# A change to a kernel

A Trainium2 kernel in raw Bass. Each change is traced through the code before it is run; then its result is given, and at the end why.

## The inputs

From the reference program:

~~~python
kernel_name = 'mk_gnn_ffn_d1_gnn_r8_481e9d'
~~~

The reference program's inputs, by name, type and shape:

~~~text
x: float32 [12500, 256]
src: int32 [200000]
dst: int32 [200000]
edge_weight: float32 [200000]
L0_gnn_W1: float32 [256, 256]
L0_gnn_b1: float32 [256]
L0_gnn_W2: float32 [256, 256]
L0_gnn_b2: float32 [256]
L0_ffn_W1: float32 [256, 1024]
L0_ffn_b1: float32 [1024]
L0_ffn_Wg: float32 [1024, 8]
L0_ffn_bg: float32 [8]
L0_ffn_Wd: float32 [8, 1024, 256]
L0_ffn_bd: float32 [8, 256]
~~~

## The kernel

This version passes the check below. Parts that the changes do not touch are left out, as marked.

~~~python
import concourse.bass as bass
from concourse import mybir
from contextlib import ExitStack
P = 128
def bass_gnn_then_routed_ffn(
    nc: bass.Bass,
    x: bass.AP,
    src: bass.AP,
    dst: bass.AP,
    edge_weight: bass.AP,
    gnn_W1: bass.AP,
    gnn_b1: bass.AP,
    gnn_W2: bass.AP,
    gnn_b2: bass.AP,
    ffn_W1: bass.AP,
    ffn_b1: bass.AP,
    ffn_Wg: bass.AP,
    ffn_bg: bass.AP,
    ffn_Wd: bass.AP,
    ffn_bd: bass.AP,
    out: bass.AP,
):
    f32, i32, i16 = mybir.dt.float32, mybir.dt.int32, mybir.dt.int16
    ALU, ACT, AX = mybir.AluOpType, mybir.ActivationFunctionType, mybir.AxisListType
    N, C = x.shape
    E = dst.shape[0]
    HID = ffn_W1.shape[1]
    NX = ffn_Wg.shape[1]
    KC = C // P
    KH = HID // P
    T = 4
    GE = T * P
    W = 96
    SLOTS = 8
    HALF = SLOTS // 2
    ITERS = -(-E // (GE * SLOTS))
    NG = ITERS * SLOTS
    NH = NG // HALF
    NB = -(-N // P)
    LAST = N - (NB - 1) * P
    NPAD = NB * P
    LEAD = 3
    DEPTH = 5
    AGG = NPAD + W
    GCH = -(-NG // P)
    AHEAD = 4
    TBL = NG + AHEAD * HALF
    FULL_ROWS = E // GE
    LAST_EDGES = E - FULL_ROWS * GE
    BODY = (GCH - 1) * P
    TAILG = NG - BODY
    NT = NB + NX - 1
    QB = 4
    RING = 2 * QB
    LB = 7
    LV = 5
    PAY = HID + C
    FAR = float(NT * P)
    PG = P + NX
    PERB = 512 // PG
    FUSED = 2 * PERB
    EPS = 1e-5
    PACK = 14
    KWIN = (N - 1) // W
    LNT = 7
    LNR = LNT * P
    LNC = NB // LNT
    RAWI = LNC // 2 + 1
    LNSHORT = LNC * LNR - N
    assert NH - 1 + LEAD >= NB
    assert SLOTS == 2 * HALF and HALF == 4 and NB < 256 and NPAD < (1 << PACK)
    assert NB % (2 * LB) == 0 and C + (KH - FUSED) * P <= 512 and 0 < TAILG <= 32 and FULL_ROWS > BODY
    assert NB == LNC * LNT and LNC == 2 * (RAWI - 1) and RAWI % 2 == 0 and LNC == 14 and NT % RING == 1 and NH < P
    assert ITERS % 2 == 1 and ITERS > RAWI + 2
    xn_d = nc.dram_tensor("xn_scratch", [N, C], f32, kind="Internal").ap()
    h1_d = nc.dram_tensor("h1_scratch", [NPAD, C], f32, kind="Internal").ap()
    pay_d = nc.dram_tensor("pay_scratch", [NPAD, PAY], f32, kind="Internal").ap()
    ctx = ExitStack()
    with ctx:
        def sb(name, shape, dt=f32):
            return ctx.enter_context(nc.sbuf_tensor(name, shape, dt))
        def ps(name, shape):
            return ctx.enter_context(nc.psum_tensor(name, shape, f32))
        def sem(name):
            return ctx.enter_context(nc.semaphore(name))
# ... lines 86 to 91 left out
        S = sb("S", [P, HALF, T, W])
# ... lines 93 to 104 left out
        ident = sb("ident", [P, P])
# ... lines 106 to 109 left out
        stage = sb("stage", [P, KC, P])
# ... lines 111 to 113 left out
        HT = work[:, 0:HID].rearrange("p (k n) -> p k n", k=KH)
# ... lines 115 to 126 left out
        LG = sb("LG", [P, NB + DEPTH + 1, NX])
        lgflat = LG[:, :, :].rearrange("p b e -> p (b e)")
        lg0 = 0
        def of_logits(*shape):
            nonlocal lg0
            n = 1
            for d in shape:
                n *= d
            lg0 += n
            assert lg0 <= (NB + DEPTH + 1) * NX
            return lgflat[:, lg0 - n:lg0]
# ... lines 138 to 142 left out
        xstd, xrstd, xnmr = (of_logits(LNT) for _ in range(3))
        epsc = sb("epsc", [P, 1])
        prefer = sb("prefer", [P, NX])
        iota_p = sb("iota_p", [P, P])
        iota_w, tnum = iota_p[:, 0:W], iota_p[:, 0:NT]
        node = sb("node", [P, NB])
        lists = sb("lists", [P, 2, NT])
        ids = sb("ids", [P, RING], i32)
        etab = sb("etab", [1, NT], i32)
        flat = aggT[:, :, :].rearrange("p k n -> p (k n)")
        RW = GCH * GE
        def table(n, dt=f32):
            v = flat[:, n * RW:(n + 1) * RW]
            return (v if dt is f32 else v.bitcast(dt)).rearrange("p (c e) -> p c e", c=GCH)
        rdst_i, rsrc_i, rwgt, rdst, rsrc, rrel = table(0, i32), table(1, i32), table(2), table(3), table(4), table(5)
        def gvec(n, dt=f32):
            v = flat[:, 6 * RW + n * GCH:6 * RW + (n + 1) * GCH]
            return v if dt is f32 else v.bitcast(dt)
        def grow(n, dt=f32):
            v = work[0:1, n * GCH * P:(n + 1) * GCH * P]
            return v if dt is f32 else v.bitcast(dt)
        rflat = rows[:, :, :, :].rearrange("p s t c -> p (s t c)")
        def gate(n):
            return rflat[:, n * NB * NX:(n + 1) * NB * NX].rearrange("p (b e) -> p b e", e=NX)
        def per_node(n):
            return rflat[:, 7 * NB * NX + n * NB:7 * NB * NX + (n + 1) * NB]
        wdk = flat[:, 0:NX * KH * C].rearrange("p (k xc) -> p k xc", k=KH)
# ... lines 170 to 172 left out
        obuf = flat[:, o2:o2 + QB * C].rearrange("p (b c) -> p b c", b=QB)
        payx = flat[:, o2 + QB * C:o2 + QB * C + QB * PAY].rearrange("p (b f) -> p b f", b=QB)
        o3 = o2 + QB * C
        lane_is = flat[:, o3:o3 + 2 * LB * P].rearrange("p (s b n) -> p s b n", s=2, b=LB)
        o4 = o3 + 2 * LB * P
        in_tile = work[:, 0:2 * LB * NT].rearrange("p (s b n) -> p s b n", s=2, b=LB)
        tile_is = flat[:, o4:o4 + 4 * LB * NT].rearrange("p (s b v n) -> p s b v n", s=2, b=LB, v=2)
        HTx = work[:, 0:2 * HID].rearrange("p (b k n) -> p b k n", b=2, k=KH)
        assert max(o3 + QB * PAY, o4 + 4 * LB * NT) <= KC * AGG and 6 * RW + 8 * GCH <= KC * AGG
        assert 8 * GCH * P <= 16 * C and 7 * NB * NX + 16 * NB <= SLOTS * T * C
        pA = ps("pA", [P, 2, 512])
        pZ = ps("pZ", [P, 512])
        pT = ps("pT", [P, 512])
        pB = ps("pB", [P, 1024])
        pC = ps("pC", [P, 1024])
        pOV = pZ[:, C:C + KC * W]
        pROW = (pC[0:1, 0:NG], pT[0:1, 0:NG])
        pL = pT[:, 0:2 * NT]
        pF = pC[:, :].rearrange("p (b n) -> p b n", b=2)[:, :, 0:PERB * PG].rearrange("p b (c g) -> p b c g", g=PG)
        pLG = pZ[:, C + KC * W:C + KC * W + NX]
        def group_sum(u):
            at = u % 2 * C
            return pA[:, u // 2, at:at + KC * W]
        block = ctx.enter_context(nc.Block())
        s_held = {e.engine: sem(f"held_{n}") for n, e in
                  (("sync", nc.sync), ("pool", nc.gpsimd), ("dve", nc.vector), ("act", nc.scalar))}
        s_const = sem("constants_ready")
        NCONST = 10
# ... lines 201 to 264 left out
        s_gate = sem("dve_gate_step")
        s_dlog = sem("logits_less_max_ready")
        s_gexp = sem("gate_exp_ready")
        s_oh = sem("choice_ready")
        s_rank = sem("ranks_ready")
        s_in = sem("in_tile_ready")
        s_tile = sem("place_matrices_ready")
        s_tgate = sem("gate_matrices_ready")
        s_lmm = sem("list_products_done")
        s_wd = sem("expert_weights_loaded")
        s_et = sem("dve_expert_table_step")
        s_etr = sem("expert_table_ready")
        s_ids = sem("ids_staged")
        s_pg = [sem(f"payload_gathered_{i}") for i in range(QB)]
        s_eT = sem("expert_tile_transposed")
# ... lines 280 to 282 left out
        s_yb = sem("expert_output_biased")
        s_o = sem("output_tile_ready")
        s_out = [sem(f"output_scattered_{i}") for i in range(QB)]
        def need(eng, semaphore, value):
            if isinstance(value, int) and value < 1:
                return
            eng.wait_ge(semaphore, value)
        def hold(eng, semaphore, value):
            if isinstance(value, int) and value < 1:
                return
            eng.wait_ge(semaphore, value)
            if not isinstance(value, int):
                eng.sem_inc(s_held[eng.engine], 1)
        class Steps:
            def __init__(self, eng, semaphore):
                self.eng, self.sem, self.base, self.n = eng, semaphore, 0, 0
            def then(self, ins, own=False):
                self.n += 1
                ins.then_inc(self.sem, 1)
                (hold if own else need)(self.eng, self.sem, self.base + self.n)
        def within(value, low, high):
            return nc.s_assert_within(value, low, high, skip_runtime_bounds_check_because=
                                      "windows end at the group's largest dst, which is below the number of nodes")
        def runs(eng, count):
            yield 0
            with eng.Fori(1, count - 1) as i:
                yield i
            yield count - 1
        def block_of(j):
            return bass.ds(j * -P + (NB - 1) * P, P)
        def flows(k, j):
            return not isinstance(j, int) or j - k < NB
        def half_flags(eng, layer, h):
            v = eng.value_load(regs[0:1, bass.ds(h, 1), 0 if layer else 3], min_val=0, max_val=(1 << 17) - 1)
            return v >> 16, (v >> 8) & 255, v & 255
        def overflow_windows(eng, g):
            ws = eng.value_load(wins[0:1, bass.ds(g, 1), 0], min_val=0, max_val=NG * P)
            we = eng.value_load(wins[0:1, bass.ds(g, 1), 1], min_val=0, max_val=NG * P)
            return ws, we
        def ticks(eng, start, end, tick):
            with eng.If(start < end):
                with eng.Fori(start, end) as j:
                    tick(nc.s_assert_within(j, 0, NB - 1, skip_runtime_bounds_check_because=
                                            "the table's last end is the number of blocks"))
        @block.sync
        def _(sp):
            tables = ((rsrc_i, src, s_rows[0]), (rdst_i, dst, s_rows[1]), (rwgt, edge_weight, s_rows[2]))
            def body(to, frm, done):
                sp.dma_start(to[:, 0:GCH - 1, :],
                             frm[0:BODY * GE].rearrange("(c p e) -> p c e", p=P, e=GE)).then_inc(done, 16)
            def tail(to, frm, done):
                sp.dma_start(to[0:FULL_ROWS - BODY, GCH - 1, :],
                             frm[BODY * GE:FULL_ROWS * GE].rearrange("(p e) -> p e", e=GE)).then_inc(done, 16)
                sp.dma_start(to[FULL_ROWS - BODY:FULL_ROWS - BODY + 1, GCH - 1, 0:LAST_EDGES],
                             frm[FULL_ROWS * GE:E].rearrange("(a e) -> a e", a=1)).then_inc(done, 16)
# ... lines 338 to 364 left out
            def load_x(j):
                if isinstance(j, int) and j == 0:
                    sp.dma_start(xb[0:LAST, :], x[(NB - 1) * P:N, :]).then_inc(s_xb, 16)
                else:
                    sp.dma_start(xb, x[block_of(j), :]).then_inc(s_xb, 16)
            load_x(0)
            def blocks_io(j, load=None, x1_rows=True, hidden_rows=True):
                if x1_rows or load is not None:
                    sp.wait_ge(s_elu[1], j + 2)
                if load is not None:
                    load()
                if x1_rows:
                    sp.dma_start(pay_d[block_of(j - 1), HID:PAY], x1).then_inc(s_x1st, 16)
                    sp.wait_ge(s_x1st, 16 * j)
                sp.sem_inc(s_free[1], 1)
# ... lines 380 to 389 left out
                blocks_io(j, x1_rows=j == NB)
            sp.wait_ge(s_stage[1], NB + 1)
            for k in range(KH):
                sp.dma_start(wdk[:, k, :].rearrange("p (x c) -> p x c", x=NX),
                             ffn_Wd[:, k * P:(k + 1) * P, :].rearrange("x p c -> p x c")).then_inc(s_wd, 16)
            sp.dma_start(bd, ffn_bd.rearrange("x (a c) -> a (x c)", a=1).to_broadcast([P, NX * C])).then_inc(s_wd, 16)
            sp.wait_ge(s_out[0], 16 * (NT // QB + 1))
            for q in range(1, QB):
                sp.wait_ge(s_out[q], 16 * (NT // QB))
        @block.gpsimd
        def _(pool):
            pool.memset(rdst_i[0:TAILG, GCH - 1, :], N - 1).then_inc(s_rows_clear, 1)
            pool.memset(rsrc_i[0:TAILG, GCH - 1, :], 0).then_inc(s_rows_clear, 1)
            pool.memset(rwgt[0:TAILG, GCH - 1, :], 0.0).then_inc(s_rows_clear, 1)
            pool.memset(ones[:, :], 1.0).then_inc(s_const, 1)
            pool.memset(zeros[:, :, :], 0.0).then_inc(s_const, 1)
            pool.wait_ge(s_const, 2)
            pool.affine_select(out=ident[:, :], in_=ones[:, :], compare_op=ALU.is_equal, fill=0.0, base=0,
                               pattern=[[-1, P]], channel_multiplier=1).then_inc(s_const, 1)
# ... lines 409 to 412 left out
            for t in (tdst, twgt, tsrc):
                pool.memset(t[:, :, NG:TBL], 0.0).then_inc(s_tbl_clear, 1)
            for to, pattern, base, per_lane in ((woff, [[W, KWIN + 1]], 0, 0),
                                                (prefer, [[-1, NX]], NX, 0), (iota_p, [[1, P]], 0, 0),
# ... lines 417 to 419 left out
            def gathers(layer, source, i, par, half):
                for u in range(HALF):
                    s = half * HALF + u
                    if u == 0:
                        hold(pool, s_idx[layer], 2 * i + half + 1)
                    hold(pool, s_mm[layer], SLOTS * i + s + 1)
                    for t in range(T):
                        at = idx[:, 2 * par + half, u, t:t + 1]
                        pool.indirect_dma_start(rows[:, s, t, :], None, source,
                                                bass.IndirectOffsetOnAxis(at, 0))\
                            .then_inc(s_gath[layer][s], 16)
            def iteration(layer, source, i, par):
                for half in range(2):
                    gathers(layer, source, i, par, half)
            pool.wait_ge(s_tcopied, 3 * GCH)
            with pool.Fori(0, RAWI // 2) as q:
                for par in range(2):
                    iteration(0, x, 2 * q + par, par)
            gathers(0, x, RAWI, RAWI % 2, 0)
            pool.wait_ge(s_xst, 16 * LNC + 1)
            gathers(0, xn_d, RAWI, RAWI % 2, 1)
            iteration(0, xn_d, RAWI + 1, (RAWI + 1) % 2)
# ... lines 442 to 444 left out
            iteration(0, xn_d, ITERS - 1, (ITERS - 1) % 2)
            pool.wait_ge(s_h1st, 16 * NB)
            with pool.Fori(0, ITERS // 2) as q:
                for par in range(2):
                    iteration(1, h1_d, 2 * q + par, par)
            iteration(1, h1_d, ITERS - 1, (ITERS - 1) % 2)
            pool.wait_ge(s_payst, 16 * NB)
            pool.wait_ge(s_x1st, 16 * NB)
            def gather(t, q, r):
                hold(pool, s_ids, t + 1)
                pool.indirect_dma_start(payx[:, q, :], None, pay_d,
                                        bass.IndirectOffsetOnAxis(ids[:, r:r + 1], 0)).then_inc(s_pg[q], 16)
            def scatter(t, q, r):
                hold(pool, s_o, t + 3)
                pool.indirect_dma_start(out, bass.IndirectOffsetOnAxis(ids[:, r:r + 1], 0), obuf[:, q, :],
                                        None, bounds_check=N - 1, oob_is_err=False).then_inc(s_out[q], 16)
            for q in range(QB):
                gather(q, q, q)
            for i in runs(pool, NT // RING):
                for r in range(RING):
                    t = RING * i + r
                    scatter(t, r % QB, r)
                    if not isinstance(t, int) or t + QB < NT:
                        gather(t + QB, r % QB, (r + QB) % RING)
            scatter(NT - 1, 0, 0)
        @block.scalar
        def _(act):
            def copy_table(n):
                c = n % GCH
                cnt = P if c < GCH - 1 else TAILG
                act.wait_ge(s_tT, n + 1)
                at = NG - c * P - cnt
                act.activation((tsrc, twgt, tdst)[n // GCH][:, :, at:at + cnt],
                               pB[:, (n % 2) * 512:(n % 2 + 1) * 512].rearrange("p (t g) -> p t g", t=T)[:, :, 0:cnt],
                               ACT.Copy).then_inc(s_tcopied, 1)
            act.wait_ge(s_const, 2)
            act.activation(aggT[:, 1, :], zeros[:, 0, 0:1].to_broadcast([P, AGG]), ACT.Copy).then_inc(s_aggclear, 1)
            for n in range(3 * GCH):
                copy_table(n)
            act.wait_ge(s_const, NCONST)
            act.wait_ge(s_grow, 1)
            act.wait_ge(s_tcopied, 3 * GCH)
            act.activation(aggT[:, 0, :], zeros[:, 0, 0:1].to_broadcast([P, AGG]), ACT.Copy).then_inc(s_aggclear, 1)
            act.wait_ge(s_regs, 1)
            def stage_block(layer, j, h):
                act.wait_ge(s_add[layer], HALF * h + HALF)
                hold(act, s_z[layer], j + 1)
                act.activation(stage[:, :, :], aggT[:, :, block_of(j)],
                               ACT.Copy).then_inc(s_stage[layer], 1)
            def exponent(layer, j):
                act.wait_ge(s_zb[layer], j + 2)
                act.wait_ge(s_elu[layer], j + 1)
                act.activation(zneg[:, :], zb[:, :], ACT.Relu, scale=-1.0).then_inc(s_zneg[layer], 1)
                act.wait_ge(s_zneg[layer], j + 1)
                act.activation(zexp[:, :], zneg[:, :], ACT.Exp, scale=-1.0).then_inc(s_zexp[layer], 1)
            def tick1(j, h):
                if flows(0, j):
                    stage_block(0, j, h)
                exponent(0, j)
                if flows(0, j):
                    hold(act, s_stage[0], j + 2)
                    act.activation(aggT[:, :, block_of(j)], zeros[:, :, :], ACT.Copy).then_inc(s_blkclear, 1)
            def tick2(j, h):
                if flows(0, j):
                    stage_block(1, j, h)
                if flows(1, j):
                    exponent(1, j)
                if flows(2, j):
                    act.wait_ge(s_var2, j + 1)
                    act.wait_ge(s_xn2, j + 1)
                    act.activation(bstd[:, 0:1], bmv[:, 1:2], ACT.Sqrt, bias=epsc[:, :]).then_inc(s_std2, 1)
                act.wait_ge(s_hback, j + 2)
                act.wait_ge(s_payfree, j + 1)
                act.activation(payh[:, 0:FUSED * P].rearrange("p (b c n) -> p b c n", b=2, n=P), pF[:, :, :, 0:P],
                               ACT.Copy)
                act.activation(payh[:, FUSED * P:], pT[:, C:C + (KH - FUSED) * P], ACT.Copy).then_inc(s_payc, 1)
                if flows(4, j):
                    act.wait_ge(s_hb, j + 2)
                    act.wait_ge(s_log, j + 2)
                    act.activation(HT, hid, ACT.Gelu).then_inc(s_gelu, 1)
            for sm in (s_stage[0], s_zexp[0], s_stage[1], s_zexp[1], s_std2, s_gelu, s_payc):
                act.sem_inc(sm, 1)
            def chunk_rows(c):
                at = c * LNR - ((c + 3) >> 4) * LNSHORT - ((c + 2) >> 4) * LNR
                return bass.ds(at if isinstance(c, int) else nc.s_assert_within(
                    at, 0, N - LNR, skip_runtime_bounds_check_because="the last chunk ends at the last row"), LNR)
            def load_chunk(c, buf):
                act.dma_start(xc[buf], x[chunk_rows(c), :].rearrange("(p t) f -> p t f", t=LNT)).then_inc(s_xin, 16)
            def row_root(pair, s):
                act.wait_ge(s_var, pair + 1)
                act.activation(std[:, s:s + 2, :], mv[:, s:s + 2, :, 1], ACT.Sqrt, bias=epsc[:, :]).then_inc(s_std, 1)
            def row_normalise(pair, s):
                act.wait_ge(s_nmr, pair + 1)
                for n in range(2):
                    for t in range(T):
                        last = act.activation(rows[:, s + n, t, :], rows[:, s + n, t, :], ACT.Identity,
                                              bias=nmr[:, s + n, t:t + 1], scale=rstd[:, s + n, t:t + 1])
                    last.then_inc(s_na, 1)
            def chunk_root(c):
                act.wait_ge(s_xvar, c + 1)
                act.activation(xstd[:, :], xmv[:, :, 1], ACT.Sqrt, bias=epsc[:, :]).then_inc(s_xstd, 1)
            def chunk_normalise(c, buf):
                act.wait_ge(s_xnmr, c + 1)
                for t in range(LNT):
                    last = act.activation(xc[buf][:, t, :], xc[buf][:, t, :], ACT.Identity,
                                          bias=xnmr[:, t:t + 1], scale=xrstd[:, t:t + 1])
                last.then_inc(s_xna, 1)
            def chunk_store(c, buf):
                hold(act, s_xna, c + 1)
                act.dma_start(xn_d[chunk_rows(c), :].rearrange("(p t) f -> p t f", t=LNT), xc[buf])\
                   .then_inc(s_xst, 16)
# ... lines 556 to 583 left out
            for layer in range(2):
# ... lines 585 to 591 left out
                if layer == 0:
                    tick1(NB, None)
            for j in range(NB, NB + DEPTH):
                tick2(j, None)
            act.wait_ge(s_dlog, 1)
            act.activation(gate(1), gate(0), ACT.Exp).then_inc(s_gexp, 1)
            GATE, NUM = per_node(4), per_node(12)
            for c in range(NB // LB):
                n = c % 2
                need(act, s_lmm, c - 1)
                act.wait_ge(s_in, c + 1)
                for k in range(LB):
                    b = c * LB + k
                    if k >= LV:
                        act.activation(tile_is[:, n, k, 0, :], in_tile[:, n, k, :], ACT.Copy, scale=NUM[:, b:b + 1])
                    last = act.activation(tile_is[:, n, k, 1, :], in_tile[:, n, k, :], ACT.Copy, scale=GATE[:, b:b + 1])
                last.then_inc(s_tgate, 1)
            def copy_half(t, b2):
                act.wait_ge(s_eT, t + 1)
                act.wait_ge(s_y, t + 1)
                act.activation(HTx[:, b2, 0:KH // 2, :],
                               (pB, pC)[b2][:, 0:512].rearrange("p (k n) -> p k n", k=KH // 2),
                               ACT.Copy).then_inc(s_eTa, 1)
            with act.Fori(0, NT // 2) as i:
                for b2 in range(2):
# ... lines 617 to 619 left out
        def _(dve):
# ... lines 621 to 623 left out
            def stage_idx(layer, h, at):
                to = idx[:, bass.ds(at, 1), :, :].rearrange("p a g t -> p (a g) t")
                v.tensor_copy(to, tsrc[:, :, bass.ds(h * HALF, HALF)].rearrange("p t g -> p g t"))\
                 .then_inc(s_idx[layer], 1)
            def tables():
# ... lines 629 to 635 left out
                LO, HI, D, Q = gvec(0), gvec(1), gvec(2), gvec(3)
# ... lines 637 to 660 left out
            dve.wait_ge(s_const, 4)
            v.tensor_copy(identg[:, :, 0:P], ident[:, :].unsqueeze(1).to_broadcast([P, KH, P])).then_inc(s_const, 1)
            dve.wait_ge(s_grow, 1)
            LOr, HIr, NVf, INC, STA = grow(1, i32), grow(0), grow(2), grow(3), grow(4)
# ... lines 665 to 678 left out
            A, B, R = grow(5), grow(6), grow(7, i32)
            FL = grow(2)
            FLX = (grow(1), grow(2))
# ... lines 682 to 704 left out
            for word, ends, to in ((0, A1, 3), (1, A, 0)):
                F = FLX[word]
# ... lines 707 to 722 left out
            def build_S(layer, g, half):
                dve.wait_ge(s_mm[layer], g + (SLOTS - HALF + 1))
                for t in range(T):
                    last = v.tensor_scalar(S[:, half, t, :], iota_w[:, :], tdst[:, t, bass.ds(g, 1)],
                                           twgt[:, t, bass.ds(g, 1)], ALU.is_equal, ALU.mult)
                last.then_inc(s_S[layer], 1)
            def overflow(layer, g, base):
                ws, we = overflow_windows(dve, g)
                with dve.If(ws < we):
                    with dve.Fori(ws, we) as w:
                        k = within(w - ws + 1, 1, KWIN)
                        v.tensor_scalar(cur[:, :], tdst[:, :, bass.ds(g, 1)].rearrange("p t g -> p (t g)"),
                                        woff[:, bass.ds(k, 1)], None, ALU.subtract).then_inc(s_ovc[layer], 1)
                        dve.wait_ge(s_ovc[layer], w + 1)
                        for t in range(T):
# ... lines 738 to 746 left out
            def bases_of(h, u):
                pair = dve.value_load(regs[0:1, bass.ds(h, 1), 1 + u // 2], min_val=0,
                                      max_val=(1 << 2 * PACK) - 1)
                return [nc.s_assert_within(one, 0, N - 1, skip_runtime_bounds_check_because=
                                           "a dst is below the number of nodes")
                        for one in (pair & ((1 << PACK) - 1), pair >> PACK)]
            def wide_groups(layer, h):
                hold(dve, s_add[layer], HALF * h + HALF)
                for u in range(0, HALF, 2):
                    bases = bases_of(h, u)
                    for n in range(2):
                        overflow(layer, HALF * h + u + n, bases[n])
            def pair_ready(layer, h, u):
                bases = bases_of(h, u)
                dve.wait_ge(s_mm[layer], HALF * h + u + 2 + SLOTS)
                return bases
            def edges_group(layer, h, u, base):
                g = HALF * h + u
                hold(dve, s_add[layer], g + HALF)
                to = aggT[:, :, bass.ds(base, W)]
                v.tensor_tensor(to, to, group_sum(u).rearrange("p (k n) -> p k n", k=KC), ALU.add)\
                 .then_inc(s_add[layer], 1)
                build_S(layer, g + HALF, u)
            def row_statistics(pair, s, value):
                for n in range(2):
                    dve.wait_ge(s_gath[0][s + n], value)
                    for t in range(T):
                        last = v.bn_stats(stats[:, s + n, t, :], rows[:, s + n, t, :])
                last.then_inc(s_st, 1)
                hold(dve, s_st, pair + 1)
                for n in range(2):
                    for t in range(T):
                        last = v.bn_aggr(mv[:, s + n, t, :], stats[:, s + n, t, :])
                last.then_inc(s_var, 1)
            def row_scales(pair, s):
                dve.wait_ge(s_std, pair + 1)
                v.reciprocal(rstd[:, s:s + 2, :], std[:, s:s + 2, :]).then_inc(s_rstd, 1)
                dve.wait_ge(s_rstd, pair + 1)
                v.scalar_tensor_tensor(out=nmr[:, s:s + 2, :], in0=mv[:, s:s + 2, :, 0], scalar=-1.0,
                                       in1=rstd[:, s:s + 2, :], op0=ALU.mult, op1=ALU.mult).then_inc(s_nmr, 1)
            def chunk_statistics(c, buf):
                dve.wait_ge(s_xin, 16 * (c + 1))
                for t in range(LNT):
                    last = v.bn_stats(xstats[:, t, :], xc[buf][:, t, :])
                last.then_inc(s_xs, 1)
                hold(dve, s_xs, c + 1)
                for t in range(LNT):
                    last = v.bn_aggr(xmv[:, t, :], xstats[:, t, :])
                last.then_inc(s_xvar, 1)
            def chunk_scales(c):
                dve.wait_ge(s_xstd, c + 1)
                v.reciprocal(xrstd[:, :], xstd[:, :]).then_inc(s_xrstd, 1)
                dve.wait_ge(s_xrstd, c + 1)
                v.scalar_tensor_tensor(out=xnmr[:, :], in0=xmv[:, :, 0], scalar=-1.0, in1=xrstd[:, :],
                                       op0=ALU.mult, op1=ALU.mult).then_inc(s_xnmr, 1)
            def z_biased(layer, j):
                dve.wait_ge(s_z[layer], j + 1)
                dve.wait_ge(s_zexp[layer], j + 1)
                dve.wait_ge(s_elu[layer], j + 1)
                v.tensor_tensor(zb[:, :], pZ[:, 0:C], brow[:, layer * C:(layer + 1) * C], ALU.add)\
                 .then_inc(s_zb[layer], 1)
            def elu(layer, j, to):
                dve.wait_ge(s_zexp[layer], j + 2)
                v.tensor_scalar(zexp[:, :], zexp[:, :], -1.0, None, ALU.add).then_inc(s_eln[layer], 1)
                if layer == 0:
                    dve.wait_ge(s_free[0], j + 1)
                dve.wait_ge(s_eln[layer], j + 1)
                return v.scalar_tensor_tensor(out=to, in0=zb[:, :], scalar=0.0, in1=zexp[:, :],
                                              op0=ALU.max, op1=ALU.add)
            def tick1(j):
                z_biased(0, j)
                elu(0, j, hout).then_inc(s_elu[0], 1)
            bc = Steps(dve, s_tick)
            def logits_before(j):
                dve.wait_ge(s_payc, j + 1)
                dve.wait_ge(s_log, j + 1)
                v.tensor_reduce(lgpart[:, 0, :], pF[:, :, :, P:PG].rearrange("p b c e -> p e b c"),
                                axis=AX.XY, op=ALU.add)
                v.tensor_tensor(lgpart[:, 1, :], pLG, brow[:, 2 * C:2 * C + NX], ALU.add).then_inc(s_lgp, 1)
                dve.wait_ge(s_lgp, j + 1)
                v.tensor_tensor(LG[:, bass.ds(j * -1 + (NB + DEPTH), 1), :].rearrange("p b e -> p (b e)"), lgpart[:, 0, :],
                                lgpart[:, 1, :], ALU.add).then_inc(s_lg, 1)
            def tick2(j):
                bc.base, bc.n = 3 * j, 0
                if flows(1, j):
                    z_biased(1, j)
                logits_before(j)
                if flows(3, j):
                    dve.wait_ge(s_xT, j + 1)
                    dve.wait_ge(s_hT, j + 1)
                    v.tensor_copy(xnT, pT[:, 0:C].rearrange("p (k n) -> p k n", k=KC)).then_inc(s_xTc, 1)
                if flows(4, j):
                    dve.wait_ge(s_hT, j + 1)
                    dve.wait_ge(s_gelu, j + 1)
                    v.tensor_tensor(hid, pB[:, :].rearrange("p (k n) -> p k n", k=KH),
                                    b1col[:, :].unsqueeze(2).to_broadcast([P, KH, P]), ALU.add).then_inc(s_hb, 1)
                if flows(1, j):
                    bc.then(elu(1, j, zb[:, :]))
                if flows(2, j):
                    dve.wait_ge(s_std2, j + 2)
                    bc.then(v.reciprocal(bstd[:, 1:2], bstd[:, 0:1]))
                    dve.wait_ge(s_xT, j + 1)
                    v.tensor_scalar(xn2, x1, bmv[:, 0:1], bstd[:, 1:2], ALU.subtract, ALU.mult).then_inc(s_xn2, 1)
                if flows(1, j):
                    dve.wait_ge(s_xb, 16 * (j + 1))
                    dve.wait_ge(s_free[1], j + 1)
                    dve.wait_ge(s_xn2, j + 2)
                    v.tensor_tensor(x1, zb[:, :], xb, ALU.add).then_inc(s_elu[1], 1)
                    dve.wait_ge(s_elu[1], j + 2)
                    bc.then(v.bn_stats(bstat[:, :], x1), own=True)
                    v.bn_aggr(bmv[:, :], bstat[:, :]).then_inc(s_var2, 1)
# ... lines 858 to 923 left out
            DL, EX, SC, OH, CNT, INC, PL = (gate(n) for n in range(7))
            MX, EM, SM, RS, GATE, SMX, VAL, AT, FARV, PLACE, TIL, LAN, NUM = (per_node(n) for n in range(13))
            PLi, TLi = (per_node(n).bitcast(i32) for n in (13, 14))
            def wide(a):
                return a.unsqueeze(2).to_broadcast([P, NB, NX])
            def across(a):
                return a.unsqueeze(1).to_broadcast([P, NB, NX])
# ... lines 931 to 937 left out
            gc.then(v.tensor_tensor(SC, SC, across(prefer[:, :]), ALU.mult))
            gc.then(v.tensor_reduce(SMX, SC, axis=AX.X, op=ALU.max))
            gc.then(v.tensor_tensor(SC, SC, wide(SMX), ALU.is_equal))
            v.tensor_tensor(OH, SC, wide(VAL), ALU.mult).then_inc(s_oh, 1)
            gc.then(v.tensor_reduce(SM, EX, axis=AX.X, op=ALU.add))
            gc.then(v.reciprocal(RS, SM))
            gc.then(v.tensor_tensor(GATE, EM, RS, ALU.mult))
            dve.wait_ge(s_rank, 1)
            HB = NB // 2
            for n in range(2):
                gc.then(v.tensor_copy(CNT[:, n * HB:(n + 1) * HB, :],
                                      pC[:, n * 512:n * 512 + HB * NX].rearrange("p (b e) -> p b e", e=NX)))
            for e in range(NX):
# ... lines 951 to 973 left out
            gc.then(v.scalar_tensor_tensor(out=LAN, in0=TIL, scalar=-float(P), in1=PLACE,
                                           op0=ALU.mult, op1=ALU.add))
            gc.then(v.tensor_scalar(NUM, node[:, :], -float(N), None, ALU.add))
            for c in range(NB // LB):
                n = c % 2
                need(dve, s_lmm, c - 1)
                need(dve, s_tgate, c - 1)
                def blocks(a, width, count=LB):
                    return a[:, c * LB:c * LB + count].unsqueeze(2).to_broadcast([P, count, width])
                v.tensor_tensor(in_tile[:, n, :, :], tnum[:, :].unsqueeze(1).to_broadcast([P, LB, NT]),
                                blocks(TIL, NT), ALU.is_equal).then_inc(s_in, 1)
                v.tensor_tensor(lane_is[:, n, :, :], iota_p[:, :].unsqueeze(1).to_broadcast([P, LB, P]),
                                blocks(LAN, P), ALU.is_equal)
                dve.wait_ge(s_in, c + 1)
                v.tensor_tensor(tile_is[:, n, 0:LV, 0, :], in_tile[:, n, 0:LV, :], blocks(NUM, NT, LV), ALU.mult)\
                 .then_inc(s_tile, 1)
            dve.wait_ge(s_lmm, NB // LB)
            et = Steps(dve, s_et)
            et.then(v.tensor_scalar(lists[:, 0, :], pL[:, 0:NT], float(N), None, ALU.add))
            et.then(v.tensor_copy(lists[:, 1, :], pL[:, NT:2 * NT]))
            def stage_ids(t, r):
                v.tensor_copy(ids[:, r:r + 1], lists[:, 0, bass.ds(t, 1)]).then_inc(s_ids, 1)
            for q in range(QB):
                stage_ids(q, q)
            starts = starts[0:1, :]
            ex, tmp = zneg[0:1, 0:NT], zneg[0:1, NT:2 * NT]
            et.then(v.memset(ex, 0.0))
            for e in range(1, NX):
                et.then(v.tensor_scalar(tmp, tnum[0:1, :], starts[:, e:e + 1], None, ALU.is_ge))
                et.then(v.tensor_tensor(ex, ex, tmp, ALU.add))
            v.tensor_scalar(etab[0:1, :], ex, float(C), None, ALU.mult).then_inc(s_etr, 1)
            dve.wait_ge(s_wd, 16 * (KH + 1))
            dve.wait_ge(s_etr, 1)
            def copy_half(t, b2):
                dve.wait_ge(s_eT, t + 1)
                v.tensor_copy(HTx[:, b2, KH // 2:KH, :],
                              (pB, pC)[b2][:, 512:1024].rearrange("p (k n) -> p k n", k=KH // 2)).then_inc(s_eTd, 1)
            def output(t, q):
                ec = dve.value_load(etab[0:1, bass.ds(t, 1)], min_val=0, max_val=(NX - 1) * C)
                dve.wait_ge(s_y, t + 3)
                v.tensor_tensor(obuf[:, q, :], pA[:, q % 2, 0:C], bd[:, bass.ds(ec, C)], ALU.add).then_inc(s_yb, 1)
                dve.wait_ge(s_yb, t + 1)
                v.scalar_tensor_tensor(out=obuf[:, q, :], in0=obuf[:, q, :], scalar=lists[:, 1, bass.ds(t, 1)],
                                       in1=payx[:, q, HID:PAY], op0=ALU.mult, op1=ALU.add).then_inc(s_o, 1)
            copy_half(0, 0)
            for i in runs(dve, NT // RING):
                for r in range(RING):
                    t, q = RING * i + r, r % QB
                    copy_half(t + 1, (r + 1) % 2)
                    need(dve, s_out[q], 16 * (2 * i + r // QB))
                    output(t, q)
                    if not isinstance(t, int) or t + QB < NT:
                        stage_ids(t + QB, (r + QB) % RING)
            dve.wait_ge(s_out[0], 16 * (NT // QB))
            output(NT - 1, 0)
        @block.tensor
        def _(pe):
            mm = nc.tensor.matmul
            for layer in range(2):
                pe.sem_inc(s_mm[layer], SLOTS)
            pe.wait_ge(s_const, 4)
            def transposed(n, rowtable, c):
                cnt = P if c < GCH - 1 else TAILG
                need(pe, s_tcopied, n - 1)
                for t in range(T):
                    at = (n % 2) * 512 + t * P
                    last = mm(pB[:, at:at + cnt], rowtable[0:cnt, c, t * P:(t + 1) * P],
                              flip[0:cnt, P - cnt:P], start=True, stop=True)
                last.then_inc(s_tT, 1)
# ... lines 1043 to 1065 left out
            def products(slot, Sx, to, semaphore):
                for k in range(KC):
                    for t in range(T):
                        last = mm(to[:, k * W:(k + 1) * W], rows[:, slot, t, k * P:(k + 1) * P], Sx[:, t, :],
                                  start=(t == 0), stop=(t == T - 1))
                last.then_inc(semaphore, 1)
            def z_part(layer, j):
                wg = (wg1, wg2)[layer]
                pe.wait_ge(s_stage[layer], j + 2)
                pe.wait_ge(s_zb[layer], j + 2)
                for k in range(KC):
                    last = mm(pZ[:, 0:C], stage[:, k, :], wg[:, k, :], start=(k == 0), stop=(k == KC - 1))
                last.then_inc(s_z[layer], 1)
            def tick1(j):
                z_part(0, j)
            def tick2(j):
                if flows(4, j - 1):
                    pe.wait_ge(s_gelu, j + 1)
                pe.wait_ge(s_payc, j + 1)
                pe.wait_ge(s_lg, j + 2)
                for m in range(FUSED):
                    mm(pF[:, m // PERB, m % PERB, :], HT[:, m, :], identg[:, m, :], start=True, stop=True)
                if flows(3, j):
                    pe.wait_ge(s_xTc, j + 2)
                for m in range(FUSED, KH):
                    at = C + (m - FUSED) * P
                    last = nc.tensor.transpose(pT[:, at:at + P], HT[:, m, :], ident[:, :])
                last.then_inc(s_hback, 1)
                if flows(1, j):
                    pe.wait_ge(s_zb[1], j + 2)
                for m in range(FUSED, KH):
                    last = mm(pLG, HT[:, m, :], identg[:, m, P:PG], start=(m == FUSED), stop=(m == KH - 1))
                last.then_inc(s_log, 1)
                if flows(3, j):
                    pe.wait_ge(s_hb, j + 2)
                    for m in range(KH):
                        for k in range(KC):
                            last = mm(pB[:, m * P:(m + 1) * P], w1[:, k, m * P:(m + 1) * P], xnT[:, k, :],
                                      start=(k == 0), stop=(k == KC - 1))
                    last.then_inc(s_hT, 1)
                if flows(0, j):
                    z_part(1, j)
                if flows(2, j):
                    pe.wait_ge(s_xn2, j + 2)
                    pe.wait_ge(s_payc, j + 2)
                    for k in range(KC):
                        last = nc.tensor.transpose(pT[:, k * P:(k + 1) * P], xn2[:, k * P:(k + 1) * P], ident[:, :])
                    last.then_inc(s_xT, 1)
            def rows_ready(layer, i, h, u, half, raw):
                if raw:
                    pe.wait_ge(s_na, HALF * h + u + 1)
                else:
                    pe.wait_ge(s_gath[layer][half * HALF + u], 16 * T * (i + 1))
# ... lines 1119 to 1155 left out
            HB = NB // 2
            for to, what in ((pB, upto), (pC, ones)):
                for n in range(2):
                    last = mm(to[:, n * 512:n * 512 + HB * NX], what[:, :],
                              gate(3)[:, n * HB:(n + 1) * HB, :].rearrange("p b e -> p (b e)"), start=True, stop=True)
            last.then_inc(s_rank, 1)
            pe.wait_ge(s_xTc, NB + 3)
            for i in runs(pe, NB // (2 * LB)):
                for n in range(2):
                    pe.wait_ge(s_tile, 2 * i + n + 1)
                    pe.wait_ge(s_tgate, 2 * i + n + 1)
                    for k in range(LB):
                        outer = isinstance(i, int)
                        last = mm(pL, lane_is[:, n, k, :], tile_is[:, n, k, :, :].rearrange("p v n -> p (v n)"),
                                  start=(outer and i == 0 and n == 0 and k == 0),
                                  stop=(outer and i > 0 and n == 1 and k == LB - 1))
                    last.then_inc(s_lmm, 1)
            pe.wait_ge(s_wd, 16 * (KH + 1))
            pe.wait_ge(s_etr, 1)
            def transpose_tile(i, q):
                pe.wait_ge(s_pg[q], 16 * (i + 1))
                for m in range(KH):
                    last = nc.tensor.transpose((pB, pC)[q % 2][:, m * P:(m + 1) * P],
                                               payx[:, q, m * P:(m + 1) * P], ident[:, :])
                last.then_inc(s_eT, 1)
            def expert(t, q):
                ec = pe.value_load(etab[0:1, bass.ds(t, 1)], min_val=0, max_val=(NX - 1) * C)
                pe.wait_ge(s_o, t + 1)
                pe.wait_ge(s_eTa, t + 1)
                pe.wait_ge(s_eTd, t + 1)
                for m in range(KH):
                    last = mm(pA[:, q % 2, 0:C], HTx[:, q % 2, m, :], wdk[:, m, bass.ds(ec, C)],
                              start=(m == 0), stop=(m == KH - 1))
                last.then_inc(s_y, 1)
# ... lines 1190 to 1195 left out
_INS = ['x', 'src', 'dst', 'edge_weight', 'L0_gnn_W1', 'L0_gnn_b1', 'L0_gnn_W2', 'L0_gnn_b2',
        'L0_ffn_W1', 'L0_ffn_b1', 'L0_ffn_Wg', 'L0_ffn_bg', 'L0_ffn_Wd', 'L0_ffn_bd']
def kernel(**inputs):
# ... lines 1199 to 1204 left out
    for name in _INS:
        a = _np.ascontiguousarray(inputs[name])
        arrays[f"in_{name}_dram"] = a
        args.append(nc.dram_tensor(f"in_{name}_dram", a.shape, _mybir.dt.from_np(a.dtype), kind="ExternalInput").ap())
    args.append(nc.dram_tensor("out_0_dram", inputs['x'].shape, _mybir.dt.float32, kind="ExternalOutput").ap())
# ... lines 1210 to 1214 left out
~~~

## The check

Each version is built for the chip and then run in the instruction-level simulator with its race detector on. The run must end, and the outputs must be finite and agree with the reference within bounds. A version can fail by a data race, a semaphore race, a deadlock, NaN or inf, wrong values, a read of memory that it has not written, or a refusal by the build. The simulator fills memory that was never written with NaN and refuses most reads of bytes that still belong to an earlier tile.

## Change 1, to the kernel above

~~~diff
--- before.py
+++ after.py
@@ -53,7 +53,6 @@
     QB = 4
     RING = 2 * QB
     LB = 7
-    LV = 5
     PAY = HID + C
     FAR = float(NT * P)
     PG = P + NX
@@ -74,6 +73,7 @@
     assert ITERS % 2 == 1 and ITERS > RAWI + 2
     xn_d = nc.dram_tensor("xn_scratch", [N, C], f32, kind="Internal").ap()
     h1_d = nc.dram_tensor("h1_scratch", [NPAD, C], f32, kind="Internal").ap()
+    gate_d = nc.dram_tensor("gate_scratch", [NB, P], f32, kind="Internal").ap()
     pay_d = nc.dram_tensor("pay_scratch", [NPAD, PAY], f32, kind="Internal").ap()
     ctx = ExitStack()
     with ctx:
@@ -146,7 +146,8 @@
         iota_p = sb("iota_p", [P, P])
         iota_w, tnum = iota_p[:, 0:W], iota_p[:, 0:NT]
         node = sb("node", [P, NB])
-        lists = sb("lists", [P, 2, NT])
+        lists = sb("lists", [P, NT])
+        gates = sb("gates", [P, QB])
         ids = sb("ids", [P, RING], i32)
         etab = sb("etab", [1, NT], i32)
         flat = aggT[:, :, :].rearrange("p k n -> p (k n)")
@@ -176,9 +177,9 @@
         lane_is = flat[:, o3:o3 + 2 * LB * P].rearrange("p (s b n) -> p s b n", s=2, b=LB)
         o4 = o3 + 2 * LB * P
         in_tile = work[:, 0:2 * LB * NT].rearrange("p (s b n) -> p s b n", s=2, b=LB)
-        tile_is = flat[:, o4:o4 + 4 * LB * NT].rearrange("p (s b v n) -> p s b v n", s=2, b=LB, v=2)
+        tile_is = flat[:, o4:o4 + 2 * LB * NT].rearrange("p (s b n) -> p s b n", s=2, b=LB)
         HTx = work[:, 0:2 * HID].rearrange("p (b k n) -> p b k n", b=2, k=KH)
-        assert max(o3 + QB * PAY, o4 + 4 * LB * NT) <= KC * AGG and 6 * RW + 8 * GCH <= KC * AGG
+        assert max(o3 + QB * PAY, o4 + 2 * LB * NT) <= KC * AGG and 6 * RW + 8 * GCH <= KC * AGG
         assert 8 * GCH * P <= 16 * C and 7 * NB * NX + 16 * NB <= SLOTS * T * C
         pA = ps("pA", [P, 2, 512])
         pZ = ps("pZ", [P, 512])
@@ -187,7 +188,8 @@
         pC = ps("pC", [P, 1024])
         pOV = pZ[:, C:C + KC * W]
         pROW = (pC[0:1, 0:NG], pT[0:1, 0:NG])
-        pL = pT[:, 0:2 * NT]
+        pL = pT[:, 0:NT]
+        pG = pZ[0:NB, 0:P]
         pF = pC[:, :].rearrange("p (b n) -> p b n", b=2)[:, :, 0:PERB * PG].rearrange("p b (c g) -> p b c g", g=PG)
         pLG = pZ[:, C + KC * W:C + KC * W + NX]
         def group_sum(u):
@@ -268,8 +270,13 @@
         s_oh = sem("choice_ready")
         s_rank = sem("ranks_ready")
         s_in = sem("in_tile_ready")
+        s_lane = sem("lane_matrices_ready")
         s_tile = sem("place_matrices_ready")
-        s_tgate = sem("gate_matrices_ready")
+        s_gfin = sem("gates_ready")
+        s_gT = sem("gates_transposed")
+        s_gTc = sem("gates_transpose_copied")
+        s_gst = sem("gates_stored")
+        s_gg = [sem(f"gates_gathered_{i}") for i in range(QB)]
         s_lmm = sem("list_products_done")
         s_wd = sem("expert_weights_loaded")
         s_et = sem("dve_expert_table_step")
@@ -393,6 +400,8 @@
                 sp.dma_start(wdk[:, k, :].rearrange("p (x c) -> p x c", x=NX),
                              ffn_Wd[:, k * P:(k + 1) * P, :].rearrange("x p c -> p x c")).then_inc(s_wd, 16)
             sp.dma_start(bd, ffn_bd.rearrange("x (a c) -> a (x c)", a=1).to_broadcast([P, NX * C])).then_inc(s_wd, 16)
+            sp.wait_ge(s_gTc, 1)
+            sp.dma_start(gate_d, stage[0:NB, 0, :]).then_inc(s_gst, 16)
             sp.wait_ge(s_out[0], 16 * (NT // QB + 1))
             for q in range(1, QB):
                 sp.wait_ge(s_out[q], 16 * (NT // QB))
@@ -454,18 +463,26 @@
                 hold(pool, s_ids, t + 1)
                 pool.indirect_dma_start(payx[:, q, :], None, pay_d,
                                         bass.IndirectOffsetOnAxis(ids[:, r:r + 1], 0)).then_inc(s_pg[q], 16)
+            def gather_gates(t, q, r):
+                hold(pool, s_o, t - QB + 3)
+                pool.indirect_dma_start(gates[:, q:q + 1], None, gate_d.rearrange("b (p a) -> (b p) a", a=1),
+                                        bass.IndirectOffsetOnAxis(ids[:, r:r + 1], 0)).then_inc(s_gg[q], 16)
             def scatter(t, q, r):
                 hold(pool, s_o, t + 3)
                 pool.indirect_dma_start(out, bass.IndirectOffsetOnAxis(ids[:, r:r + 1], 0), obuf[:, q, :],
                                         None, bounds_check=N - 1, oob_is_err=False).then_inc(s_out[q], 16)
             for q in range(QB):
                 gather(q, q, q)
+            pool.wait_ge(s_gst, 16)
+            for q in range(QB):
+                gather_gates(q, q, q)
             for i in runs(pool, NT // RING):
                 for r in range(RING):
                     t = RING * i + r
                     scatter(t, r % QB, r)
                     if not isinstance(t, int) or t + QB < NT:
                         gather(t + QB, r % QB, (r + QB) % RING)
+                        gather_gates(t + QB, r % QB, (r + QB) % RING)
             scatter(NT - 1, 0, 0)
         @block.scalar
         def _(act):
@@ -595,17 +612,18 @@
                 tick2(j, None)
             act.wait_ge(s_dlog, 1)
             act.activation(gate(1), gate(0), ACT.Exp).then_inc(s_gexp, 1)
-            GATE, NUM = per_node(4), per_node(12)
+            NUM = per_node(12)
             for c in range(NB // LB):
                 n = c % 2
                 need(act, s_lmm, c - 1)
                 act.wait_ge(s_in, c + 1)
                 for k in range(LB):
-                    b = c * LB + k
-                    if k >= LV:
-                        act.activation(tile_is[:, n, k, 0, :], in_tile[:, n, k, :], ACT.Copy, scale=NUM[:, b:b + 1])
-                    last = act.activation(tile_is[:, n, k, 1, :], in_tile[:, n, k, :], ACT.Copy, scale=GATE[:, b:b + 1])
-                last.then_inc(s_tgate, 1)
+                    last = act.activation(tile_is[:, n, k, :], in_tile[:, n, k, :], ACT.Copy,
+                                          scale=NUM[:, c * LB + k:c * LB + k + 1])
+                last.then_inc(s_tile, 1)
+                if c == 1:
+                    act.wait_ge(s_gT, 1)
+                    act.activation(stage[0:NB, 0, :], pG, ACT.Copy).then_inc(s_gTc, 1)
             def copy_half(t, b2):
                 act.wait_ge(s_eT, t + 1)
                 act.wait_ge(s_y, t + 1)
@@ -941,7 +959,7 @@
             v.tensor_tensor(OH, SC, wide(VAL), ALU.mult).then_inc(s_oh, 1)
             gc.then(v.tensor_reduce(SM, EX, axis=AX.X, op=ALU.add))
             gc.then(v.reciprocal(RS, SM))
-            gc.then(v.tensor_tensor(GATE, EM, RS, ALU.mult))
+            v.tensor_tensor(GATE, EM, RS, ALU.mult).then_inc(s_gfin, 1)
             dve.wait_ge(s_rank, 1)
             HB = NB // 2
             for n in range(2):
@@ -977,22 +995,18 @@
             for c in range(NB // LB):
                 n = c % 2
                 need(dve, s_lmm, c - 1)
-                need(dve, s_tgate, c - 1)
-                def blocks(a, width, count=LB):
-                    return a[:, c * LB:c * LB + count].unsqueeze(2).to_broadcast([P, count, width])
+                need(dve, s_tile, c - 1)
+                def blocks(a, width):
+                    return a[:, c * LB:c * LB + LB].unsqueeze(2).to_broadcast([P, LB, width])
                 v.tensor_tensor(in_tile[:, n, :, :], tnum[:, :].unsqueeze(1).to_broadcast([P, LB, NT]),
                                 blocks(TIL, NT), ALU.is_equal).then_inc(s_in, 1)
                 v.tensor_tensor(lane_is[:, n, :, :], iota_p[:, :].unsqueeze(1).to_broadcast([P, LB, P]),
-                                blocks(LAN, P), ALU.is_equal)
-                dve.wait_ge(s_in, c + 1)
-                v.tensor_tensor(tile_is[:, n, 0:LV, 0, :], in_tile[:, n, 0:LV, :], blocks(NUM, NT, LV), ALU.mult)\
-                 .then_inc(s_tile, 1)
+                                blocks(LAN, P), ALU.is_equal).then_inc(s_lane, 1)
             dve.wait_ge(s_lmm, NB // LB)
             et = Steps(dve, s_et)
-            et.then(v.tensor_scalar(lists[:, 0, :], pL[:, 0:NT], float(N), None, ALU.add))
-            et.then(v.tensor_copy(lists[:, 1, :], pL[:, NT:2 * NT]))
+            et.then(v.tensor_scalar(lists[:, :], pL, float(N), None, ALU.add))
             def stage_ids(t, r):
-                v.tensor_copy(ids[:, r:r + 1], lists[:, 0, bass.ds(t, 1)]).then_inc(s_ids, 1)
+                v.tensor_copy(ids[:, r:r + 1], lists[:, bass.ds(t, 1)]).then_inc(s_ids, 1)
             for q in range(QB):
                 stage_ids(q, q)
             starts = starts[0:1, :]
@@ -1008,12 +1022,13 @@
                 dve.wait_ge(s_eT, t + 1)
                 v.tensor_copy(HTx[:, b2, KH // 2:KH, :],
                               (pB, pC)[b2][:, 512:1024].rearrange("p (k n) -> p k n", k=KH // 2)).then_inc(s_eTd, 1)
-            def output(t, q):
+            def output(t, q, nth):
                 ec = dve.value_load(etab[0:1, bass.ds(t, 1)], min_val=0, max_val=(NX - 1) * C)
                 dve.wait_ge(s_y, t + 3)
                 v.tensor_tensor(obuf[:, q, :], pA[:, q % 2, 0:C], bd[:, bass.ds(ec, C)], ALU.add).then_inc(s_yb, 1)
+                dve.wait_ge(s_gg[q], 16 * nth)
                 dve.wait_ge(s_yb, t + 1)
-                v.scalar_tensor_tensor(out=obuf[:, q, :], in0=obuf[:, q, :], scalar=lists[:, 1, bass.ds(t, 1)],
+                v.scalar_tensor_tensor(out=obuf[:, q, :], in0=obuf[:, q, :], scalar=gates[:, q:q + 1],
                                        in1=payx[:, q, HID:PAY], op0=ALU.mult, op1=ALU.add).then_inc(s_o, 1)
             copy_half(0, 0)
             for i in runs(dve, NT // RING):
@@ -1021,11 +1036,11 @@
                     t, q = RING * i + r, r % QB
                     copy_half(t + 1, (r + 1) % 2)
                     need(dve, s_out[q], 16 * (2 * i + r // QB))
-                    output(t, q)
+                    output(t, q, 2 * i + r // QB + 1)
                     if not isinstance(t, int) or t + QB < NT:
                         stage_ids(t + QB, (r + QB) % RING)
             dve.wait_ge(s_out[0], 16 * (NT // QB))
-            output(NT - 1, 0)
+            output(NT - 1, 0, NT // QB + 1)
         @block.tensor
         def _(pe):
             mm = nc.tensor.matmul
@@ -1159,14 +1174,16 @@
                     last = mm(to[:, n * 512:n * 512 + HB * NX], what[:, :],
                               gate(3)[:, n * HB:(n + 1) * HB, :].rearrange("p b e -> p (b e)"), start=True, stop=True)
             last.then_inc(s_rank, 1)
+            pe.wait_ge(s_gfin, 1)
+            nc.tensor.transpose(pG, per_node(4), ident[:, :]).then_inc(s_gT, 1)
             pe.wait_ge(s_xTc, NB + 3)
             for i in runs(pe, NB // (2 * LB)):
                 for n in range(2):
                     pe.wait_ge(s_tile, 2 * i + n + 1)
-                    pe.wait_ge(s_tgate, 2 * i + n + 1)
+                    pe.wait_ge(s_lane, 2 * i + n + 1)
                     for k in range(LB):
                         outer = isinstance(i, int)
-                        last = mm(pL, lane_is[:, n, k, :], tile_is[:, n, k, :, :].rearrange("p v n -> p (v n)"),
+                        last = mm(pL, lane_is[:, n, k, :], tile_is[:, n, k, :],
                                   start=(outer and i == 0 and n == 0 and k == 0),
                                   stop=(outer and i > 0 and n == 1 and k == LB - 1))
                     last.then_inc(s_lmm, 1)
~~~

### Trace

**Step 1. Hunks in order.**
- LV removed. DRAM `gate_d` [NB, P] added.
- `lists` becomes [P, NT]; `gates` [P, QB] is new.
- `tile_is` loses its v axis; the space assert follows.
- `pL` shrinks to NT columns of pT; `pG = pZ[0:NB, 0:P]` is new.
- Semaphores: s_tgate goes; s_lane, s_gfin, s_gT, s_gTc, s_gst and four s_gg arrive.
- Sync: store `stage[0:NB, 0, :]` to `gate_d`.
- Pool: `gather_gates` at the start and inside the loop.
- Scalar: all of `tile_is`, plus a copy of `pG` to `stage` at c == 1.
- Vector: GATE signals s_gfin; the NUM product is removed; lane_is signals s_lane; `output` waits for s_gg and reads `gates`.
- Tensor: transpose of `per_node(4)`; s_lane replaces s_tgate; `pL` product is narrower.

**Step 2. Sizes.** NB == LNC*LNT with LNC == 14 and LNT = 7 gives NB = 98 and NPAD = 12544. `NT % RING == 1` with NT = 97 + NX makes NX a multiple of 8; NX = 8 gives NT = 105 and NT // RING = 13. `lists` loses 105 floats per partition and `gates` adds 4, so SBUF shrinks. The net semaphore growth is eight; the full count lies partly in omitted lines, and the Trainium skill gives 256.

**Step 3. Is the transpose legal, and is bank pZ free?** `nc.tensor.transpose(pG, per_node(4), ident[:, :])` takes fp32 [128, 98] from SBUF with a 128 by 128 identity and gives [98, 128], 512 bytes per partition, inside one bank. The Trainium skill's PSUM page warns that any two engines on one bank and quadrant collide. Earlier Vector reads of pZ are `z_biased` and `pLG` in `logits_before`; both precede GATE, since GATE is computed from the logits. `pe.wait_ge(s_gfin, 1)` therefore puts the transpose after them. Scalar reads pG only after s_gT. Later printed Tensor writes go to pT, pA, pB and pC. No printed access overlaps.

**Step 4. Does GATE reach the transpose whole?** `v.tensor_tensor(GATE, EM, RS, ALU.mult).then_inc(s_gfin, 1)` fires on completion, and RS was waited for by `gc.then`. The step count lives in `Steps.n`, so dropping one `then` lowers later waits and increments alike. No later printed Vector instruction reads GATE, so the missing own-wait costs nothing.

**Step 5. Is stage safe?** Its last Tensor reads are `z_part(1, j)`, earlier in Tensor's order than the transpose; matmuls complete in program order, so s_gT covers them. Scalar itself wrote `stage` before. Sync waits `s_gTc >= 1`, then stores; no one writes `stage` after that. Closed by `sp.wait_ge(s_gTc, 1)`.

**Step 6. The place matrices.** Take c = 0: Vector writes in_tile[0] and signals s_in = 1, then lane_is with s_lane = 1. Scalar waits s_in >= 1, writes seven slices and signals s_tile = 1. NUM is ready because `gc.then` waited for it before the first s_in. Tensor waits s_tile >= 1 and s_lane >= 1, one semaphore for each producer.
For c = 2, Vector needs s_lmm >= 1 and s_tile >= 1: products of c = 0 are done (lane_is free) and Scalar has read in_tile[0]. Scalar needs s_lmm >= 1 before rewriting tile_is[0]. For c = 13 the thresholds are 12, matching buffer 1 of c = 11. The removed `dve.wait_ge(s_in, c + 1)` guarded only the removed product. Every tile_is slice has a writer, because the `k >= LV` condition is gone.

**Step 7. Can the new waits form a cycle?** Scalar stops at c == 1 for s_gT after raising s_tile to 2. Tensor issues the transpose before its list loop and needs only s_gfin. Vector raises s_gfin before `dve.wait_ge(s_rank, 1)`, and Tensor's rank products precede its s_gfin wait, so both advance. Sync waits for s_gTc after the weight loads are issued. Pool issues four payload gathers, then waits s_gst = 16; none of the path to s_gst needs Pool. No cycle.

**Step 8. Gather thresholds.** `scatter` waits t + 3 for the output of tile t, so s_o starts at 2 (its start lies in omitted lines; `expert(0)` also needs at least 1 before any output). `hold(pool, s_o, t - QB + 3)`: tiles 0 and 1 give -1 and 0, skipped; tiles 2 and 3 ask for 1 and 2, met by the start value. Within the loop tile t + 4 asks for t + 3, which means output t has finished reading `gates[:, q]`, and the preceding scatter has already waited for that value. The overwrite is ordered.

**Step 9. s_gg counts.** `output(t, q, 2 * i + r // QB + 1)`: t = 0 waits 16; t = 4 waits 32 on slot 0; i = 6, r = 5 (t = 53, slot 1) is that slot's 14th tile, nth = 12 + 1 + 1 = 14. The last, t = 104, waits 16*27. Its gather is issued at t = 100, as 104 < 105, and slot 0 then holds 27 gathers. Tiles 101 to 103 issue none. Two gathers of one slot never overlap, by step 8.

**Step 10. Can ids be overwritten while a gate gather reads it?** `stage_ids(t + QB, ...)` replaces the ids of tile t - 4. Vector already waited in `output(t - 4)` for that tile's s_gg, and before `output(t)` for `s_out[q]`, which covers scatter t - 4. Each new ids slot is written before use: `gather` holds `s_ids >= t + 1` just ahead of `gather_gates`.

**Step 11. Do the row numbers match?** `gate_d` row b*P + p holds GATE[p, b]. LG is written at column NB + DEPTH - j; a block staged at tick k is number NB - 1 - k and its logits arrive six ticks later, giving column NB - 1 - k, its own number. Ids are node numbers that index `pay_d` by block the same way. An empty place yields id N, the same row `pay_d` is asked for; all 98 by 128 gates are stored, so the read finds written bytes. Padding gates had to be finite already, since the old product multiplied them by zeros and summed. Results for id N are dropped by `bounds_check=N - 1`.

**Step 12. Is DRAM ordered, and are the shared regions free?** `pool.wait_ge(s_gst, 16)` follows the only store. The payx range overlaps lane_is and tile_is, but the first ids are staged after `s_lmm >= 14`. HTx overlaps in_tile; the same wait covers Scalar's last read through s_tile. A [P, 1] fp32 scalar operand from SBUF is legal on Vector.

**Step 13. Forecast.** No fault is found. The riskiest access is the one-element gate gather into a reused `gates` column, closed by `hold(pool, s_o, t - QB + 3)` on one side and `dve.wait_ge(s_gg[q], 16 * nth)` on the other. What remains uncertain is the omitted start of s_o and the builder's view of a one-element indirect row. The version should pass.

Verdict before the run: it passes the check (chance of passing: 86 in 100).

### Result

The version passed the check. It also gave the right result on a Trainium2 chip.

## Why change 1 passed

A near version failed with a data race:

~~~text
RaceCondition: Single-core race (core 0)
READ(gates) without proper synchronization with prior op WRITE(gates) that updates gates_gathered_0 to 16, but this READ only waited on gates_gathered_0 >= 0. The prior op is SDMA packets on SWDGE queue 0 (qPoolDynamic) engines 0,1,2,3,4,5,6,7,8,9,10,11,12,13,14,15 (#3140 on engine 0).
Prior Instruction I-1574 :  PL DMACopy out=[dt.float32@gates_set:[[4, 128], [1, 1]]] in=[dt.float32@gate_scratch_set:[[1, 12544], [1, 1]], dt.int32@ids_set:[[8, 128], [1, 1]], R[Pool_last_index_1572]] queue=qPoolDynamic mode=Copy oob_is_err=True cce_op=AluOpType.bypass single_packet=False ant_dge_precooked=False  update:S[gates_gathered_0]+=16
[cut]
~~~

From that version to this one:

~~~diff
--- before.py
+++ after.py
@@ -1023,8 +1023,9 @@
                 v.tensor_copy(HTx[:, b2, KH // 2:KH, :],
                               (pB, pC)[b2][:, 512:1024].rearrange("p (k n) -> p k n", k=KH // 2)).then_inc(s_eTd, 1)
-            def output(t, q):
+            def output(t, q, nth):
                 ec = dve.value_load(etab[0:1, bass.ds(t, 1)], min_val=0, max_val=(NX - 1) * C)
                 dve.wait_ge(s_y, t + 3)
                 v.tensor_tensor(obuf[:, q, :], pA[:, q % 2, 0:C], bd[:, bass.ds(ec, C)], ALU.add).then_inc(s_yb, 1)
+                dve.wait_ge(s_gg[q], 16 * nth)
                 dve.wait_ge(s_yb, t + 1)
                 v.scalar_tensor_tensor(out=obuf[:, q, :], in0=obuf[:, q, :], scalar=gates[:, q:q + 1],
@@ -1036,9 +1037,9 @@
                     copy_half(t + 1, (r + 1) % 2)
                     need(dve, s_out[q], 16 * (2 * i + r // QB))
-                    output(t, q)
+                    output(t, q, 2 * i + r // QB + 1)
                     if not isinstance(t, int) or t + QB < NT:
                         stage_ids(t + QB, (r + QB) % RING)
             dve.wait_ge(s_out[0], 16 * (NT // QB))
-            output(NT - 1, 0)
+            output(NT - 1, 0, NT // QB + 1)
         @block.tensor
         def _(pe):
~~~

The fragile place is the Vector read of `gates[:, q:q + 1]`, a column that a Pool-issued DMA fills and that is reused every four tiles. `dve.wait_ge(s_gg[q], 16 * nth)` keeps it right: tile 0 waits for 16 on slot 0, tile 4 for 32, tile 104 for 16*27, each 16 times the number of gathers issued on that slot so far. The other direction is held by `hold(pool, s_o, t - QB + 3)`: tile t + 4 asks for t + 3, so the column is not refilled until output t has read it.

The near version lacked that wait and the `nth` argument. Its message says that a READ(gates) "only waited on gates_gathered_0 >= 0" after I-1574 sets it to 16. The reader's id is cut; likely it is the `scalar_tensor_tensor` of tile 0. The waits left there, `s_y` and `s_yb`, do not cover it: the chain behind `s_y` includes `s_pg`, which at tile 0 counts only payload gathers issued before the gate gather.

The deciding rule is from the Trainium skill's DMA page: a DMA's full completion increment shows that its data landed; here the payload gathers that the chain behind `s_y` counts for tile 0 were issued before its gate gather and do not show that it landed. This version also passed on a chip; the near one on a chip: not run.

The trace in hindsight. The forecast was right. Steps 8 and 9 decided it: refill after read, and a threshold matching the gathers on each slot. Recounted: 27 gathers on slot 0, nth 14 for tile 53, 14 rounds of list products, eight more semaphores.

Step 8's start value of `s_o` is inferred from the wait in `scatter`; the lines that set it are left out. Step 2 takes NX = 8 from a multiple of 8; `HB * NX` columns in one 512-column bank exclude 16. Step 3 does not mention `pOV`, also in pZ, whose reader is left out.

The pass settles step 13's two doubts, the start of `s_o` and the one-element indirect row.

To carry over. When a per-tile operand moves from a resident table to a DMA gather into reused columns, check that the reader waits, directly or through a chain of waits, until that gather's data has landed (here on its own semaphore, at 16 times the gathers issued on that slot), and that the refill waits for the read.
